# A change to a kernel

A Trainium2 kernel in Tile for eight cores. Each change is traced through the code before it is run; then its result is given, and at the end why.

## The inputs

From the reference program:

~~~python
kernel_name = 'mk_conv_preact_d2_conv_nhwc512_b660c7'
def setup_float32(seed: int = 0):
    np.random.seed(seed)
    _w = jnp.asarray
    def _rec_inputs():
        import jax
        import jax.numpy as jnp
        _gk = jax.random.key(0)
        x = -0.0002928 + 1 * jax.random.normal(jax.random.fold_in(_gk, 1), (8, 32, 32, 512), jnp.float32)
        return x
    x = _rec_inputs()
    def _L0_conv_setup():
        import jax, jax.numpy as jnp
        import numpy as np
        DIM = 512
        HEAD_DIM = 32
        NUM_HEADS = DIM // HEAD_DIM
        SCALE = HEAD_DIM ** (-0.5)
        key = jax.random.key(0)
        k1, k2, k3 = jax.random.split(key, 3)
        B, H, W, C = (8, 32, 32, DIM)
        x = jax.random.normal(k1, (B, H, W, C), dtype=jnp.float32)
        w_qkv = jax.random.normal(k2, (C, 3 * C), dtype=jnp.float32) * C ** (-0.5)
        w_proj = jax.random.normal(k3, (C, C), dtype=jnp.float32) * C ** (-0.5)
        b_proj = jnp.zeros((C,), dtype=jnp.float32)
        return {'x': x, 'w_qkv': w_qkv, 'w_proj': w_proj, 'b_proj': b_proj}
    _L0_conv_all = _L0_conv_setup()
    _L0_conv_in = {k: v for k, v in _L0_conv_all.items() if k in ('w_qkv', 'w_proj', 'b_proj', )}
    del _L0_conv_all
    def _L1_conv_setup():
        import jax, jax.numpy as jnp
        import numpy as np
        NUM_HEADS = 4
        KEY_DIM = 128
        def rel_to_abs(rel):
            B, heads, L, ww, dim = rel.shape
            flat = rel.reshape(B, heads, L, ww * (2 * ww - 1))[:, :, :, ww - 1:-1]
            return flat.reshape(B, heads, L, ww, 2 * (ww - 1))[..., :ww]
        def relative_logits(pos_q, pos_emb_w, pos_emb_h):
            q_w = jnp.transpose(pos_q, (0, 3, 1, 2, 4))
            rel_w = jnp.einsum('bhxyd,dr->bhxyr', q_w, pos_emb_w)
            rel_w = rel_to_abs(rel_w)
            q_h = jnp.transpose(pos_q, (0, 3, 2, 1, 4))
            rel_h = jnp.einsum('bhyxd,dr->bhyxr', q_h, pos_emb_h)
            rel_h = rel_to_abs(rel_h)
            rel_h = jnp.transpose(rel_h, (0, 1, 3, 2, 4))
            return rel_w[:, :, :, :, None, :] + rel_h[:, :, :, :, :, None]
        key = jax.random.key(0)
        ks = jax.random.split(key, 7)
        B, H, W, C = (8, 32, 32, 512)
        emb = NUM_HEADS * KEY_DIM
        stddev = KEY_DIM ** (-0.5)
        return {'x': jax.random.normal(ks[0], (B, H, W, C), jnp.float32), 'Wq': jax.random.normal(ks[1], (C, emb), jnp.float32) * 0.02, 'Wk': jax.random.normal(ks[2], (C, emb), jnp.float32) * 0.02, 'Wv': jax.random.normal(ks[3], (C, emb), jnp.float32) * 0.02, 'Wo': jax.random.normal(ks[4], (emb, emb), jnp.float32) * 0.02, 'pos_emb_w': jax.random.normal(ks[5], (KEY_DIM, 2 * W - 1), jnp.float32) * stddev, 'pos_emb_h': jax.random.normal(ks[6], (KEY_DIM, 2 * H - 1), jnp.float32) * stddev}
    _L1_conv_all = _L1_conv_setup()
    _L1_conv_in = {k: v for k, v in _L1_conv_all.items() if k in ('Wq', 'Wk', 'Wv', 'Wo', 'pos_emb_w', 'pos_emb_h', )}
    del _L1_conv_all
    return {
        "x": x,
        "L0_conv_w_qkv": _L0_conv_in["w_qkv"],
        "L0_conv_w_proj": _L0_conv_in["w_proj"],
        "L0_conv_b_proj": _L0_conv_in["b_proj"],
        "L1_conv_Wq": _L1_conv_in["Wq"],
        "L1_conv_Wk": _L1_conv_in["Wk"],
        "L1_conv_Wv": _L1_conv_in["Wv"],
        "L1_conv_Wo": _L1_conv_in["Wo"],
        "L1_conv_pos_emb_w": _L1_conv_in["pos_emb_w"],
        "L1_conv_pos_emb_h": _L1_conv_in["pos_emb_h"],
    }
def setup_inputs():
    return {k: jnp.asarray(v).astype(jnp.bfloat16) for k, v in setup_float32(0).items()}
~~~

## The kernel

This version passes the check below.

~~~python
import numpy as np
from concourse import mybir
import concourse.bass as bass
from concourse.libnrt import PhysicalAddress, get_dma_mask_from_physical, logical_to_physical_core_id
BF = mybir.dt.bfloat16
F32 = mybir.dt.float32
ACTF = mybir.ActivationFunctionType
ALU = mybir.AluOpType
SYNC = mybir.DependencyInfo(mybir.DependencyClass.Sync, mybir.DependencyReason.DATA)
NOSYNC = mybir.DependencyInfo(mybir.DependencyClass.NoSync, mybir.DependencyReason.DATA)
P = 128
NT = 1024
C = 512
CT = 4
KT = 8
HD0 = 32
NH0 = 16
NH1 = 4
SOLO = 9
CHUNKS = [(0, 256), (256, 256), (512, 256), (768, 128), (896, 128)]
def input_shard_spec():
    return {"x": (("core_a", "core_b", "hbm"), None, None, None)}
def kernel(tc, ins, outs):
    nc = tc.nc
    out = outs[0]
    V, A, G, T = nc.vector, nc.scalar, nc.gpsimd, nc.tensor
    grp_np = np.kron(np.eye(8), np.ones((16, 16))).astype(np.float32) / (16.0 * NT)
    with (
        tc.tile_pool(name="const", bufs=1) as cp,
        tc.tile_pool(name="big", bufs=1) as bp,
        tc.tile_pool(name="work", bufs=2) as wp,
        tc.tile_pool(name="pt", bufs=4) as ptp,
        tc.tile_pool(name="qk", bufs=3) as qkp,
    ):
        xv = ins["x"].rearrange("o x y c -> (o x y) c").rearrange("(t p) c -> p t c", p=P)
        x_nat = bp.tile([P, KT, C], BF, name="x_nat", tag="A")
        for t in range(0, KT, 2):
            eng = nc.sync if t % 4 == 0 else nc.scalar
            eng.dma_start(out=x_nat[:, t : t + 2, :], in_=xv[:, t : t + 2, :])
        ident = cp.tile([P, P], BF, name="ident")
        identf = cp.tile([P, P], F32, name="identf")
        grp = cp.tile([P, P], F32, name="grp")
        idram = nc.inline_tensor(np.eye(P, dtype=np.float32), name="ident_tab")
        gdram = nc.inline_tensor(grp_np, name="grp_tab")
        nc.scalar.dma_start(out=identf[:], in_=idram[:, :])
        wqkv0 = bp.tile([P, CT, 3 * C], BF, name="wqkv0")
        wv0 = ins["L0_conv_w_qkv"].rearrange("(c p) n -> p c n", p=P)
        nc.sync.dma_start(out=wqkv0[:, :, 0:C], in_=wv0[:, :, 0:C])
        nc.sync.dma_start(out=grp[:], in_=gdram[:, :])
        nc.sync.dma_start(out=wqkv0[:, :, C : 2 * C], in_=wv0[:, :, C : 2 * C])
        nc.sync.dma_start(out=wqkv0[:, :, 2 * C :], in_=wv0[:, :, 2 * C :])
        def load_w(name, key):
            t = bp.tile([P, CT, C], BF, name=name)
            nc.sync.dma_start(out=t[:], in_=ins[key].rearrange("(c p) n -> p c n", p=P))
            return t
        wp0 = load_w("wp0", "L0_conv_w_proj")
        bpj_b = cp.tile([P, CT], BF, name="bpj_b")
        nc.sync.dma_start(out=bpj_b[:], in_=ins["L0_conv_b_proj"].rearrange("(c p) -> p c", p=P))
        wq1 = load_w("wq1", "L1_conv_Wq")
        wk1 = load_w("wk1", "L1_conv_Wk")
        wv1 = load_w("wv1", "L1_conv_Wv")
        wo1 = load_w("wo1", "L1_conv_Wo")
        posw = cp.tile([P, 63], BF, name="posw")
        posh = cp.tile([P, 63], BF, name="posh")
        nc.sync.dma_start(out=posw[:], in_=ins["L1_conv_pos_emb_w"][:, :])
        nc.sync.dma_start(out=posh[:], in_=ins["L1_conv_pos_emb_h"][:, :])
        ones = cp.tile([P, 1], BF, name="ones")
        V.memset(ones[:], 1.0)
        warm = cp.tile([P, 512], BF, name="warm")
        V.memset(warm[:], 0.0)
        tbl = cp.tile([P, 1], BF, name="tbl")
        A.activation(tbl[:], ones[:], ACTF.Exp)
        mhalf = cp.tile([P, CT], F32, name="mhalf")
        V.memset(mhalf[:], -0.5)
        v0 = bp.tile([P, KT, NH0, HD0 + 1], BF, name="v0", tag="v")
        G.memset(v0[:, :, :, HD0 : HD0 + 1], 1.0)
        esel = cp.tile([P, NT], BF, name="esel")
        G.memset(esel[:], 0.0)
        def norm_coeffs(pg):
            pv = pg.rearrange("p (c s) -> p c s", s=2)
            gm = wp.tile([P, CT, 2], F32, name="gn_gm")
            V.tensor_copy(gm[:], pv)
            m2 = wp.tile([P, CT], F32, name="gn_m2")
            V.tensor_tensor(m2[:], pv[:, :, 0], gm[:, :, 0], ALU.mult)
            var = wp.tile([P, CT], F32, name="gn_var")
            V.scalar_tensor_tensor(var[:], pv[:, :, 1], 1e-5, m2[:], ALU.add, ALU.subtract)
            rs = wp.tile([P, CT], F32, name="gn_rs")
            G.tensor_tensor(rs[:], var[:], mhalf[:], ALU.pow)
            nb = wp.tile([P, CT], F32, name="gn_nb")
            V.scalar_tensor_tensor(nb[:], gm[:, :, 0], -1.0, rs[:], ALU.mult, ALU.mult)
            return gm, rs, nb
        def norm_apply(eng, dst, src, gm, rs, nb, c):
            if eng == "v":
                V.tensor_scalar(dst, src, gm[:, c, 0:1], rs[:, c : c + 1], ALU.subtract, ALU.mult)
            else:
                A.activation(dst, src, ACTF.Identity, bias=nb[:, c : c + 1], scale=rs[:, c : c + 1])
        def evac(eng, dst, src, scale=None):
            if eng == "v":
                if scale is None:
                    V.tensor_copy(dst, src)
                else:
                    V.tensor_scalar(dst, src, scale, None, ALU.mult)
            else:
                A.activation(dst, src, ACTF.Copy, bias=0.0, scale=1.0 if scale is None else scale)
        scale0 = float(HD0) ** -0.5
        with (
            tc.tile_pool(name="ps_sc", bufs=2, space=bass.MemoryType.PSUM) as ps_sc,
            tc.tile_pool(name="ps_av", bufs=1, space=bass.MemoryType.PSUM) as ps_av,
            tc.tile_pool(name="ps_ms", bufs=1, space=bass.MemoryType.PSUM) as ps_ms,
        ):
            def sc_tile(dt=F32, cols=1536):
                return ps_sc.tile([P, cols], dt, name="sc")
            def av_tile(dt=F32, cols=512):
                return ps_av.tile([P, cols], dt, name="av")
            def ms_tile(dt=F32, cols=512):
                return ps_ms.tile([P, cols], dt, name="ms")
            last_pe = [None]
            def in_order(inst):
                if last_pe[0] is not None:
                    tc.add_manual_dep(inst.ins, last_pe[0].ins.name, NOSYNC, reason="PE order")
                last_pe[0] = inst
                return inst
            def mmul(*args, **kwargs):
                return in_order(T.matmul(*args, **kwargs))
            def mtrans(*args, **kwargs):
                return in_order(T.transpose(*args, **kwargs))
            wtile = sc_tile()
            for i in range(8):
                mmul(wtile[:, 0:512], lhsT=warm[:, 0:P], rhs=warm[:], start=True, stop=True)
            st1 = wp.tile([P, CT, 2], F32, name="st1")
            gram = av_tile()
            sums = ms_tile()
            for t in range(KT):
                for c in range(CT):
                    xb = x_nat[:, t, c * P : (c + 1) * P]
                    mmul(
                        gram[:, c * P : (c + 1) * P],
                        lhsT=xb,
                        rhs=xb,
                        start=(t == 0 and c == 0),
                        stop=(t == KT - 1 and c == CT - 1),
                        skip_group_check=True,
                    )
                    mmul(
                        sums[:, c : c + 1],
                        lhsT=xb,
                        rhs=ones[:],
                        start=(t == 0 and c == 0),
                        stop=(t == KT - 1 and c == CT - 1),
                        skip_group_check=True,
                    )
            V.tensor_copy(ident[:], identf[:])
            for c in range(CT):
                junk = wp.tile([P, 512], BF, name="junk")
                V.scalar_tensor_tensor(
                    junk[:, 0:P],
                    gram[:, c * P : (c + 1) * P],
                    1.0,
                    identf[:],
                    ALU.mult,
                    ALU.mult,
                    accum_out=st1[:, c, 1:2],
                )
            V.tensor_copy(st1[:, :, 0], sums[:, 0:CT])
            tpa, tpb = sc_tile(BF, 3072), sc_tile(BF, 3072)
            tps = [tpa[:, 0:NT], tpa[:, NT : 2 * NT], tpa[:, 2 * NT : 3 * NT], tpb[:, 0:NT]]
            for hf in range(2):
                for t in range(hf * 4, hf * 4 + 4):
                    for c in range(CT):
                        mtrans(
                            tps[c][:, t * P : (t + 1) * P],
                            x_nat[:, t, c * P : (c + 1) * P],
                            ident[:],
                        )
            pg = ms_tile()
            mmul(pg[:, 0:8], lhsT=grp[:], rhs=st1[:].rearrange("p c s -> p (c s)"), start=True, stop=True)
            for _ in range(11):
                mmul(gram[:], lhsT=warm[:, 0:P], rhs=warm[:], start=True, stop=True)
            gm1, rs1, nb1 = norm_coeffs(pg[:, 0:8])
            xg = bp.tile([P, CT, NT], BF, name="xg", tag="xg")
            for hf in range(2):
                for c in range(CT):
                    sl = slice(hf * 512, (hf + 1) * 512)
                    norm_apply("vvva"[c], xg[:, c, sl], tps[c][:, sl], gm1, rs1, nb1, c)
            attn0 = bp.tile([P, KT, C], BF, name="attn0", tag="B")
            attnT0 = bp.tile([P, CT, NT], BF, name="attnT0", tag="attnT0")
            x1T = bp.tile([P, CT, NT], BF, name="x1T")
            qk = {}
            done = set()
            def qk_part(j, which, hf, pm, eng="v"):
                col0 = (0 if which == "q" else C) + j * P
                for c in range(CT):
                    mmul(
                        pm[:, 0:512],
                        lhsT=wqkv0[:, c, col0 : col0 + P],
                        rhs=xg[:, c, hf * 512 : (hf + 1) * 512],
                        start=(c == 0),
                        stop=(c == CT - 1),
                    )
                    if c == 1:
                        yield 1024
                evac(eng, qk[j][which][:, hf * 512 : (hf + 1) * 512], pm[:, 0:512])
                done.add((which, j, hf))
                yield 1024
            def v_part(j, g, pm):
                for i in range(4):
                    t = g * 4 + i
                    for c in range(CT):
                        mmul(
                            pm[:, i * P : (i + 1) * P],
                            lhsT=xg[:, c, t * P : (t + 1) * P],
                            rhs=wqkv0[:, c, 2 * C + j * P : 2 * C + (j + 1) * P],
                            start=(c == 0),
                            stop=(c == CT - 1),
                        )
                    if i == 1:
                        yield 1024
                V.tensor_copy(
                    v0[:, g * 4 : (g + 1) * 4, 4 * j : 4 * j + 4, 0:HD0],
                    pm[:].rearrange("p (t h d) -> p t h d", t=4, d=HD0),
                )
                done.add(("v", j, g))
                yield 1024
            def alloc_qk(j):
                qk[j] = {
                    "q": qkp.tile([P, NT], BF, name="q0"),
                    "k": qkp.tile([P, NT], BF, name="k0"),
                }
            def qkv0(j, first):
                if not first:
                    alloc_qk(j)
                    yield from qk_part(j, "q", 0, ms_tile())
                    yield from qk_part(j, "k", 0, ms_tile())
                    yield from qk_part(j, "k", 1, ms_tile())
                    yield from v_part(j, 0, ms_tile())
                yield from v_part(j, 1, ms_tile())
                yield from qk_part(j, "q", 1, ms_tile())
            def transposes0(j, q0, qn):
                pt = ms_tile(BF, 512)
                for t in range(qn // P):
                    mtrans(pt[:, t * P : (t + 1) * P], attn0[:, q0 // P + t, j * P : (j + 1) * P], ident[:])
                evac("v", attnT0[:, j, q0 : q0 + qn], pt[:, 0:qn])
            def transposes_gen(j, q0, qn):
                yield 0
                transposes0(j, q0, qn)
                yield qn
            x1a = None
            def partial_proj(hf):
                nonlocal x1a
                if hf == 0:
                    x1a = bp.tile([P, CT, NT], BF, name="x1a", tag="xg")
                sl = slice(hf * 512, (hf + 1) * 512)
                for m in range(CT):
                    pm = ms_tile()
                    for i in range(4):
                        mmul(
                            pm[:, i * P : (i + 1) * P],
                            lhsT=x_nat[:, hf * 4 + i, m * P : (m + 1) * P],
                            rhs=ident[:],
                            start=(i == 0),
                            stop=False,
                            skip_group_check=True,
                        )
                    yield 512
                    for j in range(2):
                        mmul(
                            pm[:],
                            lhsT=wp0[:, j, m * P : (m + 1) * P],
                            rhs=attnT0[:, j, sl],
                            start=False,
                            stop=(j == 1),
                            skip_group_check=True,
                        )
                    V.tensor_scalar(x1a[:, m, sl], pm[:], bpj[:, m : m + 1], None, ALU.add)
                    yield 1024
            st2 = []
            def finish_m(st, q0, qn, m, pm, on_act):
                sl = slice(q0, q0 + qn)
                for j in (2, 3):
                    mmul(
                        pm,
                        lhsT=wp0[:, j, m * P : (m + 1) * P],
                        rhs=attnT0[:, j, sl],
                        start=(j == 2),
                        stop=(j == 3 and not on_act),
                        skip_group_check=True,
                    )
                if on_act:
                    mmul(pm, lhsT=ident[:], rhs=x1a[:, m, sl], start=False, stop=True, skip_group_check=True)
                    A.activation(x1T[:, m, sl], pm, ACTF.Identity, accum_out=st[:, m, 0:1])
                    junk = wp.tile([P, 512], BF, name="junka")
                    A.activation(junk[:, 0:qn], pm, ACTF.Square, accum_out=st[:, m, 1:2])
                else:
                    V.scalar_tensor_tensor(
                        x1T[:, m, sl], pm, 0.0, x1a[:, m, sl], ALU.add, ALU.add, accum_out=st[:, m, 0:1]
                    )
                    junk = wp.tile([P, 512], BF, name="junk")
                    V.scalar_tensor_tensor(
                        junk[:, 0:qn], x1T[:, m, sl], 1.0, x1T[:, m, sl], ALU.mult, ALU.mult, accum_out=st[:, m, 1:2]
                    )
            def new_st():
                st2.append(wp.tile([P, CT, 2], F32, name=f"st2_{len(st2)}"))
                return st2[-1]
            def finish(q0, qn):
                st = new_st()
                g = 512 // qn
                for m0 in range(0, CT, g):
                    pm = ms_tile()
                    for e in range(g):
                        finish_m(st, q0, qn, m0 + e, pm[:, e * qn : (e + 1) * qn], False)
                    yield 1024
            def finish_last(q0, qn):
                st = new_st()
                pa, pb = sc_tile(), sc_tile()
                for m in range(CT):
                    pm = (pa if m < 2 else pb)[:, (m % 2) * 512 : (m % 2) * 512 + qn]
                    finish_m(st, q0, qn, m, pm, m >= 2)
            units = []
            for heads in ((0, 1, 2), (3, 4, 5), (6, 7, 8), (SOLO,), (10, 11, 12), (13, 14, 15)):
                for q0, qn in ((0, 512), (512, 256), (768, 256)) if heads[0] == 13 else ((0, 512), (512, 512)):
                    nk = 512 // qn
                    if len(heads) == 3:
                        us = [
                            [(b * 512 + e * qn, h, kt + e) for e in range(nk) for b, h in enumerate(heads)]
                            for kt in range(0, KT, nk)
                        ]
                    else:
                        us = [[(b * 512, SOLO, kt) for b, kt in enumerate(r)] for r in ((0, 1, 2), (3, 4, 5), (6, 7))]
                    for n, u in enumerate(us):
                        units.append((heads, q0, qn, u, n == 0, n == len(us) - 1))
            NU = len(units)
            sct, pts = {}, {}
            fillers = []
            def filler():
                while fillers:
                    try:
                        return next(fillers[0])
                    except StopIteration:
                        fillers.pop(0)
                return 0
            def need(key):
                while key not in done:
                    assert fillers
                    filler()
            def fill(i):
                heads, q0, qn, u, _, _ = units[i]
                for _, h, kt in u:
                    need(("q", h // 4, q0 // 512))
                    need(("k", h // 4, kt // 4))
                sc = sc_tile()
                for col, h, kt in u:
                    if h == SOLO:
                        r0, kk, qq = 32 * (col // 512), solo["k"], solo["q"]
                    else:
                        r0, kk, qq = 32 * (h % 4), qk[h // 4]["k"], qk[h // 4]["q"]
                    mmul(
                        sc[:, col : col + qn],
                        lhsT=kk[r0 : r0 + 32, kt * P : (kt + 1) * P],
                        rhs=qq[r0 : r0 + 32, q0 : q0 + qn],
                        start=True,
                        stop=True,
                    )
                sct[i] = sc
            def exps(i):
                n = units[i][2] * len(units[i][3])
                pt = ptp.tile([P, 1536], BF, name="pt")
                A.activation(pt[:, 0:n], sct.pop(i)[:, 0:n], ACTF.Exp, scale=scale0)
                pts[i] = pt
            avcur = [None]
            def avs(i):
                heads, q0, qn, u, is_first, is_last = units[i]
                nh, nt = len(heads), qn // P
                for _, h, kt in u:
                    need(("v", h // 4, kt // 4))
                if is_first:
                    avcur[0] = av_tile()
                avv = avcur[0][:, 0 : nh * nt * 33].rearrange("p (h t d) -> p h t d", h=nh, t=nt)
                pt = pts.pop(i)
                for b, (col, h, kt) in enumerate(u):
                    for t in range(nt):
                        mmul(
                            avv[:, h - heads[0], t, :],
                            lhsT=pt[:, col + t * P : col + (t + 1) * P],
                            rhs=v0[:, kt, h, :],
                            start=(is_first and b == 0 and t == 0),
                            stop=(is_last and b == len(u) - 1 and t == nt - 1),
                            skip_group_check=True,
                        )
                if is_last:
                    rc = wp.tile([P, 3, 4, 1], F32, name="rc0")
                    V.reciprocal(rc[:, 0:nh, 0:nt], avv[:, :, :, HD0 : HD0 + 1])
                    V.tensor_tensor(
                        attn0[:, q0 // P : q0 // P + nt, heads[0] * 32 : (heads[0] + nh) * 32].rearrange(
                            "p t (h d) -> p h t d", h=nh
                        ),
                        avv[:, :, :, 0:HD0],
                        rc[:, 0:nh, 0:nt].to_broadcast([P, nh, nt, HD0]),
                        ALU.mult,
                    )
                    if (heads, q0) in after:
                        fillers.extend(after[(heads, q0)]())
            def keep_clock(n):
                for _ in range(n):
                    mmul(
                        avcur[0][:, 396:512],
                        lhsT=warm[:, 0:P],
                        rhs=warm[:, 0:116],
                        start=False,
                        stop=False,
                        skip_group_check=True,
                    )
            T3, T4, T5 = (6, 7, 8), (10, 11, 12), (13, 14, 15)
            after = {
                ((3, 4, 5), 0): lambda: [transposes_gen(0, 0, 512)],
                ((3, 4, 5), 512): lambda: [transposes_gen(0, 512, 512)],
                (T3, 0): lambda: [transposes_gen(1, 0, 512)],
                (T3, 512): lambda: [transposes_gen(1, 512, 512), partial_proj(0), partial_proj(1)],
                (T4, 0): lambda: [transposes_gen(2, 0, 512)],
                (T4, 512): lambda: [transposes_gen(2, 512, 512)],
                (T5, 0): lambda: [transposes_gen(3, 0, 512), finish(0, 512)],
                (T5, 512): lambda: [transposes_gen(3, 512, 256), finish(512, 256)],
            }
            solo = {}
            def copy_solo():
                r0 = 32 * (SOLO % 4)
                for w in "qk":
                    solo[w] = wp.tile([P, NT], BF, name="solo_" + w)
                    for g in range(3):
                        nc.sync.dma_start(
                            out=solo[w][32 * g : 32 * g + 32, :], in_=qk[SOLO // 4][w][r0 : r0 + 32, :]
                        )
            alloc_qk(0)
            pq, pk = ms_tile(), av_tile()
            for c in range(CT):
                for col0, pm in ((0, pq), (C, pk)):
                    mmul(
                        pm[:],
                        lhsT=wqkv0[:, c, col0 : col0 + P],
                        rhs=xg[:, c, 0:512],
                        start=(c == 0),
                        stop=(c == CT - 1),
                    )
            evac("a", qk[0]["q"][:, 0:512], pq[:])
            evac("v", qk[0]["k"][:, 0:512], pk[:])
            done.update({("q", 0, 0), ("k", 0, 0)})
            fillers.append(qkv0(0, True))
            fillers.append(qkv0(1, False))
            fillers.append(qkv0(2, False))
            credit = 0.0
            fill(0)
            bpj = cp.tile([P, CT], F32, name="bpj")
            V.tensor_copy(bpj[:], bpj_b[:])
            for i in range(NU):
                heads = units[i][0]
                exps(i)
                if i + 1 < NU:
                    fill(i + 1)
                if i == 40:
                    copy_solo()
                if heads == (3, 4, 5) and units[i][4] and units[i][1] == 512:
                    fillers.append(qkv0(3, False))
                if i == 0:
                    for gen in (v_part(0, 0, av_tile()), qk_part(0, "k", 1, ms_tile())):
                        for _ in gen:
                            pass
                    continue
                lead = units[i - 1][4]
                if not lead:
                    avs(i - 1)
                credit += 0.9 if i < 54 else 1.0
                cols = 0
                if credit >= 1.0:
                    credit -= 1.0
                    cols = filler()
                if lead:
                    avs(i - 1)
                if cols < 800:
                    keep_clock((812 - cols) // 116)
                if i == 20:
                    for r0, ax in ((0, 1), (32, 2)):
                        cpy = V.tensor_copy(
                            esel[r0 : r0 + 32, :].rearrange("p (a b) -> p a b", b=32),
                            ident[r0 : r0 + 32, r0 : r0 + 32].unsqueeze(ax).to_broadcast([32, 32, 32]),
                        )
                        tc.add_manual_dep(cpy.ins, last_pe[0].ins.name, SYNC, reason="not in the start-up")
            avs(NU - 1)
            while fillers:
                filler()
            keep_clock(6)
            transposes0(3, 768, 256)
            keep_clock(4)
            finish_last(768, 256)
            keep_clock(12)
            pg2 = ms_tile()
            for n, st in enumerate(st2):
                mmul(
                    pg2[:, 0:8],
                    lhsT=grp[:],
                    rhs=st[:].rearrange("p c s -> p (c s)"),
                    start=(n == 0),
                    stop=(n == len(st2) - 1),
                )
            keep_clock(16)
            gm2, rs2, nb2 = norm_coeffs(pg2[:, 0:8])
        xg2 = bp.tile([P, CT, NT], BF, name="xg2", tag="A")
        for hf in range(2):
            for c in range(CT):
                sl = slice(hf * 512, (hf + 1) * 512)
                norm_apply("vvva"[c], xg2[:, c, sl], x1T[:, c, sl], gm2, rs2, nb2, c)
        with (
            tc.tile_pool(name="ps_sc1", bufs=3, space=bass.MemoryType.PSUM) as ps_sc,
            tc.tile_pool(name="ps_av1", bufs=1, space=bass.MemoryType.PSUM) as ps_av,
            tc.tile_pool(name="ps_ms1", bufs=1, space=bass.MemoryType.PSUM) as ps_ms,
        ):
            def sc_tile(dt=F32, cols=1024):
                return ps_sc.tile([P, cols], dt, name="sc1")
            def ms_tile(dt=F32, cols=512):
                return ps_ms.tile([P, cols], dt, name="ms1")
            scale1 = float(P) ** -0.5
            q1 = bp.tile([P, NH1, NT], BF, name="q1", tag="attnT0")
            k1 = bp.tile([P, NH1, NT], BF, name="k1", tag="xg")
            v1 = bp.tile([P, KT, NH1, P + 1], BF, name="v1", tag="v")
            G.memset(v1[:, :, :, P : P + 1], 1.0)
            relT = bp.tile([P, NH1, NT], BF, name="relT", tag="B")
            G.memset(relT[64:128], 0.0)
            turn = [0]
            def evac_turn(dst, src, scale=None):
                evac("va"[turn[0] % 2], dst, src, scale)
                turn[0] += 1
            def proj1(dst, w, h, scale=None):
                pm = sc_tile()
                for hf in range(2):
                    for c in range(CT):
                        T.matmul(
                            pm[:, hf * 512 : (hf + 1) * 512],
                            lhsT=w[:, c, h * P : (h + 1) * P],
                            rhs=xg2[:, c, hf * 512 : (hf + 1) * 512],
                            start=(c == 0),
                            stop=(c == CT - 1),
                        )
                evac_turn(dst, pm[:], scale)
            for h in range(NH1):
                proj1(q1[:, h, :], wq1, h, scale1)
            q1v = q1[:].rearrange("p h (x y) -> p h x y", y=32)
            rv = relT[:].rearrange("p h (x y) -> p h x y", y=32)
            for g in range(4):
                gs = slice(g * 8, (g + 1) * 8)
                proj1(k1[:, g, :], wk1, g)
                pw = sc_tile()
                pv = pw[:].rearrange("p (g h s) -> p g h s", g=8, h=4)
                for i in range(8):
                    s = g * 8 + i
                    T.matmul(pv[0:32, i], lhsT=posw[:, 31 - s : 63 - s], rhs=q1v[:, :, :, s], start=True, stop=True)
                V.tensor_copy(rv[0:32, :, :, gs].rearrange("p h x g -> p g h x"), pv[0:32])
                ph = sc_tile()
                pv = ph[:].rearrange("p (g h s) -> p g h s", g=8, h=4)
                for i in range(8):
                    s = g * 8 + i
                    T.matmul(pv[32:64, i], lhsT=posh[:, 31 - s : 63 - s], rhs=q1v[:, :, s, :], start=True, stop=True)
                A.copy(rv[32:64, :, gs, :].rearrange("p h g y -> p g h y"), pv[32:64])
            for g in range(4):
                pm = sc_tile()
                for i in range(2):
                    t = 2 * g + i
                    for c in range(CT):
                        T.matmul(
                            pm[:, i * 512 : (i + 1) * 512],
                            lhsT=xg2[:, c, t * P : (t + 1) * P],
                            rhs=wv1[:, c, :],
                            start=(c == 0),
                            stop=(c == CT - 1),
                        )
                evac_turn(
                    v1[:, 2 * g : 2 * g + 2, :, 0:P], pm[:].rearrange("p (t h d) -> p t h d", t=2, d=P)
                )
            every = [bp.tile([P, 8, (n // P) * C], BF, name=f"every{i}") for i, (_, n) in enumerate(CHUNKS)]
            mine = [bp.tile([P, (n // P) * C], BF, name=f"mine{i}") for i, (_, n) in enumerate(CHUNKS)]
            outv = out.rearrange("r x y c -> r (x y) c")
            with tc.collective(
                replica_groups=[list(range(8))], shared_outs=[e[:] for e in every], sems=len(CHUNKS)
            ) as cc:
                units = []
                for ci, (q0_, qn) in enumerate(CHUNKS):
                    nk = 1024 // qn
                    for h in range(NH1):
                        for kg in range(KT // nk):
                            units.append((ci, h, kg))
                st = {}
                def scores1(u):
                    ci, h, kg = units[u]
                    q0_, qn = CHUNKS[ci]
                    nk = 1024 // qn
                    qs = slice(q0_, q0_ + qn)
                    sc = sc_tile()
                    for i in range(nk):
                        kt = kg * nk + i
                        o = sc[:, i * qn : (i + 1) * qn]
                        T.matmul(o, lhsT=k1[:, h, kt * P : (kt + 1) * P], rhs=q1[:, h, qs], start=True, stop=False)
                        T.matmul(o, lhsT=esel[:, kt * P : (kt + 1) * P], rhs=relT[:, h, qs], start=False, stop=True)
                    st[u] = sc
                def out_chunk(ci, at1):
                    q0_, qn = CHUNKS[ci]
                    nt = qn // P
                    pt = ms_tile(BF, NH1 * qn)
                    pv_ = pt[:].rearrange("p (h t q) -> p h t q", h=NH1, t=nt)
                    for h in range(NH1):
                        for t in range(nt):
                            T.transpose(pv_[:, h, t, :], at1[:, t, h * P : (h + 1) * P], ident[:])
                    aT = wp.tile([P, NH1, nt, P], BF, name=f"aT{nt}")
                    evac("v", aT[:], pv_)
                    for t in range(nt):
                        po = ms_tile()
                        tok = slice(q0_ + t * P, q0_ + (t + 1) * P)
                        for m in range(CT):
                            T.matmul(
                                po[:, m * P : (m + 1) * P],
                                lhsT=x1T[:, m, tok],
                                rhs=ident[:],
                                start=(m == 0),
                                stop=False,
                                skip_group_check=True,
                            )
                        for h in range(NH1):
                            T.matmul(
                                po[:], lhsT=aT[:, h, t, :], rhs=wo1[:, h, :], start=False, stop=(h == NH1 - 1), skip_group_check=True
                            )
                        evac("v", mine[ci][:, t * C : (t + 1) * C], po[:])
                    gather(ci)
                def gather(ci):
                    q0_, qn = CHUNKS[ci]
                    nt = qn // P
                    ev = every[ci][:].rearrange("p r (t c) -> p r t c", t=nt)
                    ov = outv[:, q0_ : q0_ + qn, :].rearrange("r (t p) c -> p r t c", p=P)
                    for arm in tc.SwitchCoreId([mybir.EngineType.Pool, mybir.EngineType.SP], n=256):
                        rank = arm.logical % 8
                        phys = [logical_to_physical_core_id(arm.logical - rank + r, arm.node_id_4) for r in range(8)]
                        masks = [get_dma_mask_from_physical(p_, phys[0]) for p_ in phys]
                        if rank == 0:
                            if ci == 0:
                                cc.wait_entry_barrier(synchronizes=[e[:] for e in every])
                            nc.sync.dma_start(
                                out=ov[:, 0], in_=mine[ci][:].rearrange("p (t c) -> p t c", t=nt)
                            )
                            cc.wait_inc(
                                cc.sems[ci], sum(m.bit_count() for m in masks[1:]), acquire=[every[ci][:]]
                            )
                            for t in range(nt):
                                nc.sync.dma_start(out=ov[:, 1:8, t, :], in_=ev[:, 1:8, t, :])
                        else:
                            dst = PhysicalAddress.from_phys(phys[0], node_id=arm.node_id_4)
                            cc.remote_dma(
                                every[ci][:, rank, :],
                                mine[ci][:],
                                remote_sem=cc.sems[ci],
                                pid=dst.pnc,
                                routing_id=dst.rid,
                                dma_engine_mask=masks[rank],
                            )
                at1s = {}
                avt = None
                scores1(0)
                scores1(1)
                for u, (ci, h, kg) in enumerate(units):
                    q0_, qn = CHUNKS[ci]
                    nt = qn // P
                    nk = 1024 // qn
                    pt = ptp.tile([P, 1536], BF, name="pt")
                    A.activation(pt[:, 0:1024], st.pop(u)[:], ACTF.Exp)
                    if u + 2 < len(units):
                        scores1(u + 2)
                    if h == 0 and kg == 0:
                        at1s[ci] = wp.tile([P, nt, C], BF, name=f"at1_{nt}")
                    if kg == 0:
                        avt = ps_av.tile([P, 512], F32, name="av1")
                    avv = avt[:, 0 : nt * 129].rearrange("p (t d) -> p t d", t=nt)
                    for i in range(nk):
                        kt = kg * nk + i
                        for t in range(nt):
                            T.matmul(
                                avv[:, t, :],
                                lhsT=pt[:, i * qn + t * P : i * qn + (t + 1) * P],
                                rhs=v1[:, kt, h, :],
                                start=(kt == 0 and t == 0),
                                stop=(kt == KT - 1 and t == nt - 1),
                                skip_group_check=True,
                            )
                    if kg == KT // nk - 1:
                        rc = wp.tile([P, nt, 1], F32, name=f"rc1_{nt}")
                        V.reciprocal(rc[:], avv[:, :, P : P + 1])
                        V.tensor_tensor(
                            at1s[ci][:, :, h * P : (h + 1) * P], avv[:, :, 0:P], rc[:].to_broadcast([P, nt, P]), ALU.mult
                        )
                        if h == NH1 - 1:
                            out_chunk(ci, at1s[ci])
~~~

## The check

Each version is built for the chip and then run in the instruction-level simulator with its race detector on. The run must end, and the outputs must be finite and agree with the reference within bounds. A version can fail by a data race, a semaphore race, a deadlock, NaN or inf, wrong values, a read of memory that it has not written, or a refusal by the build. The simulator fills memory that was never written with NaN and refuses most reads of bytes that still belong to an earlier tile. Tile gives a tile its slot at its first write; tiles of one tag take their slots in the order in which the code first writes them, while other ready work may be reordered; a deadlock over slots is found when the kernel is built.

## Change 1, to the kernel above

~~~diff
--- before.py
+++ after.py
@@ -274,7 +274,7 @@
                     V.tensor_scalar(x1a[:, m, sl], pm[:], bpj[:, m : m + 1], None, ALU.add)
                     yield 1024
             st2 = []
-            def finish_m(st, q0, qn, m, pm, on_act):
+            def finish_mm(q0, qn, m, pm, on_act):
                 sl = slice(q0, q0 + qn)
                 for j in (2, 3):
                     mmul(
@@ -287,6 +287,9 @@
                     )
                 if on_act:
                     mmul(pm, lhsT=ident[:], rhs=x1a[:, m, sl], start=False, stop=True, skip_group_check=True)
+            def finish_x1(st, q0, qn, m, pm, on_act):
+                sl = slice(q0, q0 + qn)
+                if on_act:
                     A.activation(x1T[:, m, sl], pm, ACTF.Identity, accum_out=st[:, m, 0:1])
                     junk = wp.tile([P, 512], BF, name="junka")
                     A.activation(junk[:, 0:qn], pm, ACTF.Square, accum_out=st[:, m, 1:2])
@@ -307,27 +310,39 @@
                 for m0 in range(0, CT, g):
                     pm = ms_tile()
                     for e in range(g):
-                        finish_m(st, q0, qn, m0 + e, pm[:, e * qn : (e + 1) * qn], False)
+                        finish_mm(q0, qn, m0 + e, pm[:, e * qn : (e + 1) * qn], False)
+                    for e in range(g):
+                        finish_x1(st, q0, qn, m0 + e, pm[:, e * qn : (e + 1) * qn], False)
                     yield 1024
             def finish_last(q0, qn):
+                stp = wp.tile([P, CT, 2], F32, name="st2_part")
+                V.tensor_tensor(stp[:], st2[0][:], st2[1][:], ALU.add)
                 st = new_st()
-                pa, pb = sc_tile(), sc_tile()
-                for m in range(CT):
-                    pm = (pa if m < 2 else pb)[:, (m % 2) * 512 : (m % 2) * 512 + qn]
-                    finish_m(st, q0, qn, m, pm, m >= 2)
+                pa, pb = sc_tile(), ms_tile()
+                pms = [pb[:, 0:qn], pb[:, qn : 2 * qn], pa[:, 0:qn], pa[:, 512 : 512 + qn]]
+                for m in (2, 0, 3, 1):
+                    finish_mm(q0, qn, m, pms[m], m >= 2)
+                for m in (0, 2, 1, 3):
+                    finish_x1(st, q0, qn, m, pms[m], m >= 2)
+                sta = wp.tile([P, CT, 2], F32, name="st2_all")
+                V.tensor_tensor(sta[:], stp[:], st[:], ALU.add)
+                return sta
             units = []
-            for heads in ((0, 1, 2), (3, 4, 5), (6, 7, 8), (SOLO,), (10, 11, 12), (13, 14, 15)):
-                for q0, qn in ((0, 512), (512, 256), (768, 256)) if heads[0] == 13 else ((0, 512), (512, 512)):
-                    nk = 512 // qn
-                    if len(heads) == 3:
-                        us = [
-                            [(b * 512 + e * qn, h, kt + e) for e in range(nk) for b, h in enumerate(heads)]
-                            for kt in range(0, KT, nk)
-                        ]
-                    else:
-                        us = [[(b * 512, SOLO, kt) for b, kt in enumerate(r)] for r in ((0, 1, 2), (3, 4, 5), (6, 7))]
-                    for n, u in enumerate(us):
-                        units.append((heads, q0, qn, u, n == 0, n == len(us) - 1))
+            TRI = ((0, 1, 2), (3, 4, 5), (6, 7, 8), (10, 11, 12), (13, 14, 15))
+            groups = [(h, q0, 512) for h in (*TRI[:3], (SOLO,)) for q0 in (0, 512)]
+            groups += [(TRI[3], 0, 512), (TRI[4], 0, 512), (TRI[3], 512, 512)]
+            groups += [(TRI[4], 512, 256), (TRI[4], 768, 256)]
+            for heads, q0, qn in groups:
+                nk = 512 // qn
+                if len(heads) == 3:
+                    us = [
+                        [(b * 512 + e * qn, h, kt + e) for e in range(nk) for b, h in enumerate(heads)]
+                        for kt in range(0, KT, nk)
+                    ]
+                else:
+                    us = [[(b * 512, SOLO, kt) for b, kt in enumerate(r)] for r in ((0, 1, 2), (3, 4, 5), (6, 7))]
+                for n, u in enumerate(us):
+                    units.append((heads, q0, qn, u, n == 0, n == len(us) - 1))
             NU = len(units)
             sct, pts = {}, {}
             fillers = []
@@ -399,14 +414,14 @@
                     )
                     if (heads, q0) in after:
                         fillers.extend(after[(heads, q0)]())
-            def keep_clock(n):
-                for _ in range(n):
+            def keep_clock(n, fresh=False):
+                for i in range(n):
                     mmul(
                         avcur[0][:, 396:512],
                         lhsT=warm[:, 0:P],
                         rhs=warm[:, 0:116],
-                        start=False,
-                        stop=False,
+                        start=fresh and i == 0,
+                        stop=fresh and i == n - 1,
                         skip_group_check=True,
                     )
             T3, T4, T5 = (6, 7, 8), (10, 11, 12), (13, 14, 15)
@@ -416,8 +431,8 @@
                 (T3, 0): lambda: [transposes_gen(1, 0, 512)],
                 (T3, 512): lambda: [transposes_gen(1, 512, 512), partial_proj(0), partial_proj(1)],
                 (T4, 0): lambda: [transposes_gen(2, 0, 512)],
+                (T5, 0): lambda: [transposes_gen(3, 0, 512), finish(0, 512)],
                 (T4, 512): lambda: [transposes_gen(2, 512, 512)],
-                (T5, 0): lambda: [transposes_gen(3, 0, 512), finish(0, 512)],
                 (T5, 512): lambda: [transposes_gen(3, 512, 256), finish(512, 256)],
             }
             solo = {}
@@ -489,18 +504,12 @@
             keep_clock(6)
             transposes0(3, 768, 256)
             keep_clock(4)
-            finish_last(768, 256)
-            keep_clock(12)
-            pg2 = ms_tile()
-            for n, st in enumerate(st2):
-                mmul(
-                    pg2[:, 0:8],
-                    lhsT=grp[:],
-                    rhs=st[:].rearrange("p c s -> p (c s)"),
-                    start=(n == 0),
-                    stop=(n == len(st2) - 1),
-                )
+            sta = finish_last(768, 256)
             keep_clock(16)
+            pg2 = av_tile()
+            mmul(pg2[:, 0:8], lhsT=grp[:], rhs=sta[:].rearrange("p c s -> p (c s)"), start=True, stop=True)
+            avcur[0] = ms_tile()
+            keep_clock(16, True)
             gm2, rs2, nb2 = norm_coeffs(pg2[:, 0:8])
         xg2 = bp.tile([P, CT, NT], BF, name="xg2", tag="A")
         for hf in range(2):
~~~

### Trace

1. The diff, hunk by hunk.
- `finish_m` splits into `finish_mm` (PE, writes `pm`) and `finish_x1` (V or A, writes `x1T`, `junk`/`junka`, `st`).
- `finish` runs the matmuls of all `e` in one `ms` bank, then all evacuations.
- `finish_last` gains `stp` and `sta` (tags `st2_part`, `st2_all` in `wp`). It uses one `sc` tile and one `ms` tile and the order 2, 0, 3, 1, and returns `sta`.
- `groups` puts T5 at q0=0 before T4 at q0=512.
- `keep_clock` gains `fresh`.
- `after` only has its dict entries moved.
- In the tail, `pg2` moves to the `av` tag with one matmul over `sta`, and `avcur[0]` becomes an `ms` tile.

2. Split function. `finish_mm` takes `q0, qn, m, pm, on_act` and defines `sl`; `finish_x1` defines its own `sl`. The only callers of the old name were `finish` and `finish_last`, and both are rewritten. For `on_act` False, stop is set at j=3. For True, j=3 has stop False and the identity matmul closes the group. Each name is bound where it is used.

3. `finish` with qn=256. g=2, so m0=0 and then m0=2. In one `ms` bank, e=0 writes cols 0:256 with start at j=2, then j=3; e=1 then starts on cols 256:512. Does the second start spoil the first sum? The Trainium skill's PSUM page says that `first_mm` clears written-bits over the whole bank, not data, and harm comes only when the first group still has to accumulate. The e=0 group got its last matmul before e=1 starts, so its data stay. V then reads cols 0:256 and 256:512 after both groups. For qn=512, g=1 and the order is as before.

4. `finish_last(768, 256)`. `pms[0]` is pb 0:256, `pms[1]` is pb 256:512, `pms[2]` is pa 0:256, and `pms[3]` is pa 512:768, which lies in pa's second bank. PE order:
- m=2: j=2 start, j=3, identity, in pa bank 0.
- m=0: j=2 start, j=3, in pb.
- m=3: three matmuls in pa bank 1.
- m=1: j=2 start, j=3, in pb.

No matmul of m=0 follows m=1's start. m=2 and m=3 are in different banks.

5. Could V read m=0 in pb while PE writes m=1 in that bank? In the traced order m=1's matmuls come before `finish_x1` of m=0, and Tile serializes two engines on one bank within a tensor. V therefore waits for m=1. A reads only pa, and V reads only pb, so these two never meet in a bank. A's read of pa bank 0 after m=3's matmuls concerns different banks.

6. Operands. `scalar_tensor_tensor` reads `pm` (PSUM) and `x1a` (SBUF): one PSUM tensor input. The junk form reads SBUF twice, both from partition 0. `V.tensor_tensor(stp, st2[0], st2[1])` and the `sta` add are F32 SBUF operands of [128,4,2]. Legal.

7. Do `st2[0]` and `st2[1]` exist and are they full at `stp`? `new_st()` runs on the first `next` of each `finish` generator. `while fillers: filler()` exhausts both before `finish_last`. `finish(0,512)` writes m=0..3 in both columns; `finish(512,256)` writes m=0,1 and then 2,3. The third `st` gets m=0,1 from V and m=2,3 from A. `sta` is the sum of all three parts, covering columns 0:512, 512:768 and 768:1024 once each. The former three-matmul accumulation gave the same sum. The names `st2_0`, `st2_1`, `st2_2` are separate tags.

8. Unit list. Three triples × 2 × 8 = 48, and solo 2 × 3 = 6, giving 54. T4 at 0 is units 54–61, T5 at 0 is 62–69, T4 at 512 is 70–77, T5 at 512 is 78–81 and T5 at 768 is 82–85. NU = 86 as before. `i == 20`, `i == 40` and `i < 54` lie in unchanged units. The trigger for `qkv0(3, False)` at heads (3,4,5), q0=512 is unit 24, unchanged.

9. Order of fillers after the swap.
- avs(61), key (T4, 0): transposes of j=2, tokens 0:512. Columns 256:384 hold heads 8, 9, 10, 11, all finished for q0=0.
- avs(69), key (T5, 0): transposes of j=3, heads 12–15. Head 12 at q0=0 came with T4 in unit 61. Then `finish(0,512)` reads `attnT0[:, 2..3, 0:512]` and `x1a[:, m, 0:512]`; their writers are earlier in the FIFO list.
- avs(77), key (T4, 512): j=2, tokens 512:1024.
- avs(81), key (T5, 512): j=3, tokens 512:768. Head 12 at 512 was written at unit 77. Then `finish(512,256)` reads `attnT0[:, 2]`, queued ahead of it.
- avs(85) has key (T5, 768), absent from `after`; `transposes0(3, 768, 256)` is explicit.

Every read has an earlier writer. Had `finish(0,512)` needed anything from T4 at 512, it would fail, but its slice ends at token 512.

10. Does the longer life of `qk[2]` meet a slot problem? T4 at 512 reads `qk[2]` and `qk[3]` up to unit 77. `qkp` has three slots and the fourth allocation, j=3, takes j=0's. No fifth is made, so no writer waits for those reads. `need` for ("q",2,1), ("q",3,1) and the matching k and v keys is met by `qkv0(2)` and `qkv0(3)`.

11. `av` tile during the swap. T4 and T5 at 512 columns use 3·4·33 = 396 columns, and `keep_clock` uses 396:512. The 256 groups use 198. Each group starts with `start=True` in a fresh tile, so no overlap arises.

12. Tail, slots. `keep_clock(6)`, `(4)` and `(16)` write the old `av` tile, whose last V readers came from avs(85). `pg2 = av_tile()` is first written by the `grp` matmul, after those in PE order; it needs the old tile's release, which depends only on earlier instructions. It also waits for `sta`, which depends on `stp` and the V/A evacuations; these depend only on matmuls issued before. Then `avcur[0] = ms_tile()` is first written by `keep_clock(16, True)`, after pb's V reads. Does any instruction on the old side come later in the PE chain? None does, so no cycle forms.

13. `fresh`. i=0 has start True and i=15 has stop True, on cols 396:512 of the `ms` bank, all zeros from `warm`. Nobody reads them. `norm_coeffs` reads `pg2[:, 0:8]` in the `av` bank, which the new clock matmuls no longer touch. All 8 columns are written by one start/stop matmul. PE writing `ms` while V reads `av` is two banks.

14. PSUM and SBUF space. PSUM keeps 2×3 + 1 + 1 = 8 banks. SBUF in bytes per partition:
- const 4768.
- big: five 8192 tags, 12288, five 4096, 8448, `every` 65536 and `mine` 8192, giving 155904.
- work per buffer: 12704 before, 12768 with the two 32-byte tags; doubled, 25536.
- pt 12288, qk 12288.

The total is 210784 against about 208 KiB. The growth is 128 bytes and about 2,000 remain.

15. Phase 2. `x1T` is complete: tokens 0:512, 512:768 and 768:1024 for all m. `xg2` reuses tag A after `partial_proj`'s reads of `x_nat`. The kernel-level `st = {}` does not touch the local `st` of the finish functions, and `sta` is bound before use.

16. Weighing. No fault was found. The riskiest access is the pair of sums in one `ms` bank, m=0 and then m=1, in `finish_last`. It is closed by `for m in (2, 0, 3, 1)`, with each `finish_mm` completing its j=2, 3 pair before the next start. Second is `finish(0,512)` running ahead of T4 at 512, closed by `sl = slice(q0, q0 + qn)` ending at 512. The forecast is a pass.

Verdict before the run: it passes the check (chance of passing: 90 in 100).

### Result

The version passed the check.

## Why change 1 passed

A near version read memory that it had not written, or went out of bounds:

~~~text
concourse.bass_interp.WorkerFailure: Worker process crashed during simulation: 1 (exit code 1), 2 (exit code 1), 3 (exit code 1), 4 (exit code 1), 5 (exit code 1), 6 (exit code 1), 7 (exit code 1), 8 (exit code 1)
Worker 1 raised RuntimeError: Attempt to read data for psum tensor ms_2548 (id: 156) accessed memory that's potentially conflicting with
- ms_2505 (line 116, id: 154)
(The other workers' errors are in this exception's `raised`, and on stderr.)
~~~

From that version to this one:

~~~diff
--- before.py
+++ after.py
@@ -415,12 +415,12 @@
                     if (heads, q0) in after:
                         fillers.extend(after[(heads, q0)]())
-            def keep_clock(n):
-                for _ in range(n):
+            def keep_clock(n, fresh=False):
+                for i in range(n):
                     mmul(
                         avcur[0][:, 396:512],
                         lhsT=warm[:, 0:P],
                         rhs=warm[:, 0:116],
-                        start=False,
-                        stop=False,
+                        start=fresh and i == 0,
+                        stop=fresh and i == n - 1,
                         skip_group_check=True,
                     )
@@ -510,5 +510,5 @@
             mmul(pg2[:, 0:8], lhsT=grp[:], rhs=sta[:].rearrange("p c s -> p (c s)"), start=True, stop=True)
             avcur[0] = ms_tile()
-            keep_clock(16)
+            keep_clock(16, True)
             gm2, rs2, nb2 = norm_coeffs(pg2[:, 0:8])
         xg2 = bp.tile([P, CT, NT], BF, name="xg2", tag="A")
~~~

The place where this version could most easily have broken is the moved clock filler in the tail. `avcur[0] = ms_tile()` gives `keep_clock` a fresh tile in the single-slot `ms` tag, and the tile that held the bank before it is `pb` of `finish_last`, since no other `ms` tile is taken between them. The old filler matmuls all had `start=False`. A matmul without start adds where the written-bit is set and overwrites where it is clear; adding means reading what the bank holds. The bits belong to physical PSUM and survive a change of tile (PSUM page), and `pb`'s matmuls over columns 0:512 left those of 396:512 set.

The near version called `keep_clock(16)` here. Its message says reading `ms_2548` touched memory conflicting with `ms_2505`: the accumulation read bytes that belonged to the earlier tile. The message gives no instruction, but the two versions differ only in the flags of the filler matmuls, and the filler tile is the only `ms` tile for which those flags change. So `ms_2548` is the filler tile, and `ms_2505` is the `ms` tile before it, `pb`. The passing version differs only in `start=fresh and i == 0`, the matching stop, and `keep_clock(16, True)`. The first filler matmul clears the bank's bits and overwrites 396:512, so the next fifteen accumulate onto this tile's own zeros. The earlier `keep_clock` calls stay on the attention tile, whose group had already been opened with start.

On a chip. No chip run of this version is shown, and a pass in the simulator leaves that open.

The trace in hindsight. The forecast was right. Step 13 names the deciding flags, `start` True at i=0 on columns 396:512, but does not say what they prevent. Step 16 then ranks the `m=0`/`m=1` pair in one bank as the riskiest access and leaves the filler tile out, so the real risk is only partly closed. Recounts agree: 86 units, 8 PSUM banks, 396 columns, three `st` parts covering 512, 256 and 256 tokens, 210784 bytes of SBUF. The result settles the slot doubt of step 12 and the order of groups in steps 9 and 10 for the simulator.

To carry over. When filler or accumulating matmuls with `start=False` are pointed at a newly taken PSUM tile, check that a matmul with start opens that tile first; otherwise, where the written-bits are still set, the first one accumulates onto the previous tile's bytes.
